# A change to a kernel

A Trainium2 kernel in raw Bass. Each change is traced through the code before it is run; then its result is given, and at the end why.

## The inputs

From the reference program:

~~~python
kernel_name = 'mk_seq_postln_d1_jaxref_r4_27f0d5'
~~~

The reference program's inputs, by name, type and shape:

~~~text
L0_attn_x: float32 [4, 2048, 256]
L0_attn_wq: float32 [256, 256]
L0_attn_wk: float32 [256, 256]
L0_attn_wv: float32 [256, 256]
L0_attn_wo: float32 [256, 256]
L0_ffn_r1_w: float32 [128, 262]
L0_ffn_r1_b: float32 [128]
L0_ffn_r2_w: float32 [32, 128]
L0_ffn_w_up: float32 [32, 1024, 256]
L0_ffn_w_down: float32 [32, 256, 512]
L0_ffn_a_up: float32 [16, 256, 256]
L0_ffn_a_down: float32 [16, 256, 128]
~~~

## The kernel

This version passes the check below. Parts that the changes do not touch are left out, as marked.

~~~python
from contextlib import ExitStack
import numpy as np
import concourse.bass as bass
from concourse import mybir
P = 128
HEADS = 4
HD = 64
D = 256
HID = 128
NSTAT = 6
E = 32
TOPK = 2
# ... lines 13 to 33 left out
def wait(eng, semaphore, value, passed):
    eng.wait_ge(semaphore, value)
    if not isinstance(value, int):
        eng.sem_inc(passed, 1)
ONE = 1
AHEAD = 4
PROBS_RING = 8
PT_RING = 4
CH = 512
def raw(ap):
    return ap.bitcast(F32)
# ... lines 45 to 64 left out
def attention_slots(tiles):
    units = [(t, h) for t in reversed(range(tiles)) for h in range(HEADS)]
    banks = [t // 4 + 1 for t, _ in units]
    chunks = [(u, c) for u, n in enumerate(banks) for c in range(n)]
# ... lines 69 to 77 left out
    at, made = 0, {}
    short = start[max(tiles - 4, 0)]
    late[0].append(("xt", 0, None))
    for s in range(tiles + 2):
        n = start[s + 1] - start[s] if s < tiles else 2
        rounds = ROUNDS if start[min(s, tiles)] < short else SHORT_ROUNDS
        for r, steps in enumerate(rounds):
            offset = r * (n - 1) // (len(rounds) - 1)
            at = min(max(at, start[min(s, tiles)] + offset), total + 2)
            for k, back in steps:
# ... lines 88 to 97 left out
                if k == "sums" or k.endswith("_read") and made[k[:-5], of, when] < at:
                    early[at].append((k, of, when))
                else:
                    made[k, of, when] = at
                    late[at].append((k, of, when))
    for s in range(2, tiles):
        late[start[s - 1] - 2].append(("q_split", s, None))
    aside = {k[:2] for k, at in made.items() if k[0] in ASIDE and at >= short}
# ... lines 106 to 120 stand in the diff
    def walk(i, more, main, step):
        def steps(items):
            for kind, s, when in items:
                if when == "carried":
                    if not is_first(i):
                        step(kind, s, i - 1, True)
                elif when is None or not more:
                    step(kind, s, i, more)
# ... lines 129 to 132 left out
    def is_first(i):
        return isinstance(i, int) and i == 0
    with ExitStack() as ctx:
        def sb(name, shape, dt=F32):
            return ctx.enter_context(nc.sbuf_tensor(name, shape, dt))
        def sem(name):
# ... lines 139 to 154 stand in the diff
        w_qkv = sb("w_qkv", [P, 2, 2, 3 * D], F32R)
        w_o = sb("w_o", [P, 2, 2, D], F32R)
        w_r1 = sb("w_r1", [P, 2, 2, HID], F32R)
        w_r1s = sb("w_r1s", [NSTAT, 2, HID], F32R)
        cos_sin = sb("cos_sin", [P, 2, NT, HD // 2])
        qk = sb("qk", [P, 2, 8, HD // 2, 2])
        products = sb("products", [P, 4, 8, HD // 2])
        roped = sb("roped", [P, 8, 2, HD // 2, 2])
        sums = sb("sums", [P, 2, HEADS, 4])
        norm_by = sb("norm_by", [P, 2, HEADS, 1])
        attn = sb("attn", [P, D])
        attn_t = sb("attn_t", [P, 2, 2, P], F32R)
        y = sb("y", [P, D])
        x1 = sb("x1", [P, 2, D + NSTAT])
        x1_t = sb("x1_t", [P, 2, 2, 2, P], F32R)
        x1_ts = sb("x1_ts", [NSTAT, 2, 2, P], F32R)
# ... lines 171 to 176 stand in the diff
        rstd = sb("rstd", [P, 1])
        powers_of = sb("powers_of", [P, 2])
        power = sb("power", [P, 3])
# ... lines 180 to 184 left out
        w_raw = probs[:].rearrange("p a b -> p (a b)")
# ... lines 186 to 189 left out
        xt_upper, xt_split, v_proj, v_copied = sem("xt_upper"), sem("xt_split"), sem("v_proj"), sem("v_copied")
        qk_proj, qk_copied, rope_mul, roped_ready = sem("qk_proj"), sem("qk_copied"), sem("rope_mul"), sem("roped_ready")
        roped_twice = sem("roped_twice")
        qt_turned, kt_turned, q_copied, k_upper, k_lower = (
            sem("qt_turned"), sem("kt_turned"), sem("q_copied"), sem("k_upper"), sem("k_lower"))
# ... lines 195 to 201 stand in the diff
        wo_done, resid_done, var_ready, rstd_ready, x1_ready = (
            sem("wo_done"), sem("resid_done"), sem("var_ready"), sem("rstd_ready"), sem("x1_ready"))
        abs_ready, moments_ready, stats_ready = sem("abs_ready"), sem("moments_ready"), sem("stats_ready")
        x1_turned, x1_upper, x1_split = sem("x1_turned"), sem("x1_upper"), sem("x1_split")
        hid_done, hid_copied = sem("hid_done"), sem("hid_copied")
        x1_stored = [sem(f"x1_stored{r}") for r in range(2)]
        pool_passed, sp_passed = sem("pool_passed_a"), sem("sp_passed_a")
        block = ctx.enter_context(nc.Block())
        W_O, W_R1, W_R1S, W_END = np.cumsum([2 * 3 * D, 2 * D, 2 * HID, HID]).tolist()
# ... lines 211 to 223 left out
        def _(sp):
            sp.dma_start(w_raw[:, 0:W_O], dram["w_qkv"]).then_inc(weights_loaded, 16)
            def load_xt(b, t, r, used):
                if used is not None:
                    wait(sp, xt_split, used, sp_passed)
                sp.dma_start(x_t[:, r], dram["x_t"][b, t]).then_inc(xt_loaded[r], 16)
            for t in range(2):
                load_xt(0, t, t, None)
            sp.dma_start(cos_sin[:], dram["cos_sin"]).then_inc(weights_loaded, 16)
            sp.dma_start(w_raw[:, W_O:W_R1], dram["w_o"]).then_inc(weights_loaded, 16)
            sp.dma_start(w_raw[:, W_R1:W_R1S], dram["w_r1"]).then_inc(weights_loaded, 16)
            sp.dma_start(w_raw[0:NSTAT, W_R1S:W_END], dram["w_r1s"]).then_inc(weights_loaded, 16)
            with sp.Fori(1, NT // 2) as j:
                for r in range(2):
                    load_xt(0, 2 * j + r, r, 2 * j + r - 1)
            def store(i, s):
                m = NT * i + s
                r = s % 2
                wait(sp, x1_ready, m + 1, sp_passed)
# ... lines 243 to 248 stand in the diff
                    if more:
                        load_xt(i + 1, t, s % 2, NT * (i + 1) + s - 1)
                    if s >= 2 or not is_first(i):
                        wait(sp, resid_done, ONE + NT * i + s - 1, sp_passed)
                    row = i * S + t * P
                    sp.dma_start(x_row[:, s % 2, :], dram["x"][bass.ds(row, P), :]).then_inc(xrow_loaded[s % 2], 16)
                    if s >= 2:
# ... lines 256 to 266 stand in the diff
                pe.sem_inc(semaphore, ONE)
            def three(out, parts_l, parts_r, start=True, stop=True):
                for n, (a, b) in enumerate(((0, 0), (0, 1), (1, 0))):
                    mm = pe.matmul(out, parts_l(a), parts_r(b), start=start and n == 0, stop=stop and n == 2)
                return mm
            def project(out, ring, cols):
                for c in range(2):
                    mm = three(out, lambda a: x_t_parts[:, ring, a, c, :], lambda b: w_qkv[:, b, c, cols],
                               start=c == 0, stop=c == 1)
                return mm
            def turn_heads(out, first):
                for h in range(HEADS):
                    mm = pe.transpose(out[:, h * P:(h + 1) * P],
# ... lines 280 to 283 left out
            def first_project(n, r, start=False):
                pe.wait_ge(xt_split, n + 1)
                if not start:
                    pe.wait_ge(qk_copied, ONE + n - 1)
                project(s_ps[:, r, :], r, slice(0, 2 * D)).then_inc(qk_proj, 1)
                if not start:
                    pe.wait_ge(v_copied, ONE + n - 1)
                project(s_ps[:, 2 + r, 0:D], r, slice(2 * D, 3 * D)).then_inc(v_proj, 1)
            def first_turn(n):
                pe.wait_ge(roped_twice, n + 1)
                pe.wait_ge(q_copied, ONE + n)
                turn_heads(t_ps[:, 0, :], 0).then_inc(qt_turned, 1)
                pe.wait_ge(k_lower, ONE + n)
                turn_heads(t_ps[:, 1, :], 4).then_inc(kt_turned, 1)
# ... lines 298 to 303 left out
            def body(i, more):
                reads, users = ([], []), [None, None]
                def claim(user, k, semaphore, value, beside=None):
# ... lines 307 to 310 left out
                    reads[a].append((semaphore, value))
                    users[a] = user
                def scores(g):
# ... lines 314 to 318 left out
                    lo, hi = keys(g)
                    out = s_ps[:, bank[g], 0:hi - lo]
                    pe.wait_ge(exp_done, ONE + CHUNKS * i + former[g])
                    diagonal = c == banks[u] - 1
                    for part_ in range(2):
                        mm = pe.matmul(out, q_parts[:, s % 2, part_, h, :], k_st[:, h, lo:hi],
                                       start=part_ == 0, stop=part_ == 1 and not diagonal)
                    if diagonal:
                        mm = pe.matmul(out[:, hi - lo - P:hi - lo], ident_b[:], causal[:], start=False, stop=True)
                    mm.then_inc(scores_ready, 1)
# ... lines 329 to 340 stand in the diff
                    mm.then_inc(probs_turned, 1)
                def multiply(g):
                    u, c = chunks[g]
# ... lines 344 to 356 stand in the diff
                        scores(g + AHEAD)
                    if g < CHUNKS:
                        turn(g)
                    for j in products_at[g] if g < CHUNKS + 2 else ():
                        multiply(j)
                def step(kind, k, i, more):
                    m, n = NT * i + k, NT * (i + 1) + k
                    if kind == "proj" and more:
                        claim("proj", k, qk_copied, ONE + n + 1)
                        pe.wait_ge(xt_split, n + 1)
                        project(misc("proj", k), k % 2, slice(0, 2 * D)).then_inc(qk_proj, 1)
                    elif kind == "v" and more:
                        claim("v", k, v_copied, ONE + n + 1, beside="ot")
                        project(misc("v", k)[:, D:2 * D], k % 2, slice(2 * D, 3 * D)).then_inc(v_proj, 1)
                    elif kind == "qt" and more:
                        claim("qt", k, q_copied, ONE + n + 1)
                        pe.wait_ge(roped_twice, n + 1)
                        turn_heads(misc("qt", k), 0).then_inc(qt_turned, 1)
                    elif kind == "kt" and more:
                        claim("kt", k, k_lower, ONE + n + 1)
                        turn_heads(misc("kt", k), 4).then_inc(kt_turned, 1)
                    elif kind == "ot":
                        claim("ot", k, attn_split, m + 1)
                        pe.wait_ge(attn_ready, ONE + m + 1)
                        for c in range(2):
                            mm = pe.transpose(m_ps[:, c * P:(c + 1) * P], attn[:, c * P:(c + 1) * P], ident[:])
                        mm.then_inc(attn_turned, 1)
                    elif kind == "wo":
                        claim("wo", k, resid_done, ONE + m + 1)
                        for c in range(2):
                            mm = three(m_ps[:, 0:D], lambda a: attn_t[:, a, c, :], lambda b: w_o[:, b, c, :],
                                       start=c == 0, stop=c == 1)
                        mm.then_inc(wo_done, 1)
                    elif kind == "x1t":
# ... lines 391 to 394 left out
                        pe.transpose(m_ps[0:NSTAT, 2 * P:3 * P], x1[:, k % 2, D:D + NSTAT], ident[:]).then_inc(x1_turned, 1)
# ... lines 396 to 403 left out
                pe.wait_ge(k_lower, ONE + NT * (i + 1))
                pe.wait_ge(v_copied, ONE + NT * (i + 1))
                for g in range(AHEAD):
                    scores(g)
                walk(i, more, main, step)
                for readers in reads:
                    for semaphore, value in readers:
                        pe.wait_ge(semaphore, value)
# ... lines 412 to 418 stand in the diff
                if not start:
                    act.wait_ge(v_proj, n - 1)
                act.copy(x_t_parts[:, r, 0], x_t[:, r]).then_inc(xt_upper, 1)
            def copy_qk(out_ps, n, r):
                act.wait_ge(qk_proj, n + 1)
                act.wait_ge(rope_mul, ONE + n - 1)
# ... lines 425 to 431 stand in the diff
            def copy_qt(out_ps, n, cols):
                act.wait_ge(qt_turned, n + 1)
                act.copy(q_t[:, :, cols], out_ps.rearrange("p (h d) -> p h d", h=HEADS)).then_inc(q_copied, 1)
            def copy_kt(out_ps, n, cols):
                act.wait_ge(kt_turned, ONE + n + 1)
                act.copy(k_st[:, :, cols], out_ps.rearrange("p (h d) -> p h d", h=HEADS)).then_inc(k_upper, 1)
            def first_project(n, r, t, start=False):
                if start:
                    act.wait_ge(qk_proj, 1)
                    act.copy(qk[:, 0].rearrange("p a b c -> p (a b c)"), s_ps[:, 0, :]).then_inc(qk_copied, 1)
# ... lines 442 to 462 left out
            def body(i, more):
                def exp(g):
# ... lines 465 to 467 left out
                    lo, hi = keys(g)
                    if c == 0:
                        act.wait_ge(max_ready, len(units) * i + u + 1)
                        if h == 0:
                            if s >= 2 or not is_first(i):
                                act.wait_ge(sums_read, ONE + NT * i + s - 1)
                    act.wait_ge(probs_turned, ONE + CHUNKS * i + max(g - PROBS_RING + 1, 0))
                    act.activation(probs[:, g % PROBS_RING, 0:hi - lo], s_ps[:, bank[g], 0:hi - lo], ACT.Exp,
                                   bias=neg_max[:, u % 8:u % 8 + 1], accum_out=sums[:, s % 2, h, c:c + 1])\
                       .then_inc(exp_done, 1)
                def copy(g):
# ... lines 479 to 485 stand in the diff
                        while expd[0] <= min(upto, CHUNKS - 1) and unit_end[expd[0]] <= scored:
# ... lines 487 to 493 stand in the diff
                    act.wait_ge(scores_ready, ONE + CHUNKS * i + first_chunk[HEADS * max(s - 1, 0)])
                    t = NT - 1 - s
                    act.copy(q_parts[:, s % 2, 0], q_t[:, :, t * P:(t + 1) * P]).then_inc(q_upper, 1)
                def step(kind, k, i, more):
                    m, n, t = NT * i + k, NT * (i + 1) + k, NT - 1 - k
                    cols = slice(t * P, (t + 1) * P)
# ... lines 500 to 505 left out
                    elif kind == "proj_read" and more:
                        copy_qk(misc("proj", k), n, k % 2)
                    elif kind == "v_read" and more:
                        copy_v(misc("v", k)[:, D:2 * D], n, t)
                    elif kind == "qt_read" and more:
                        copy_qt(misc("qt", k), n, cols)
                    elif kind == "kt_read" and more:
                        copy_kt(misc("kt", k), n, cols)
# ... lines 514 to 520 stand in the diff
                        act.wait_ge(stats_ready, ONE + m)
                        row = x1[:, k % 2, 0:D]
                        act.activation(squares[:], row, ACT.Square, accum_out=powers_of[:, 1:2])
                        act.activation(absolute[:], row, ACT.Abs).then_inc(abs_ready, 1)
                    elif kind == "x1t_read":
                        act.wait_ge(x1_turned, ONE + m + 1)
                        side = 1 - k % 2
                        act.copy(x1_t[:, 0, :, side], m_ps[:, 0:D].rearrange("p (a b) -> p a b", b=P))
# ... lines 529 to 535 stand in the diff
                exp(0)
                expd = [1]
                walk(i, more, main, step)
# ... lines 539 to 545 stand in the diff
            dve.memset(part[:], 1.0 / D).then_inc(consts_set, 1)
            dve.wait_ge(weights_loaded, 80)
            for parts, src in ((w_qkv, w_raw[:, 0:W_O]), (w_o, w_raw[:, W_O:W_R1]), (w_r1, w_raw[:, W_R1:W_R1S])):
# ... lines 549 to 551 left out
                dve.tensor_tensor(lower, src, raw(upper), ALU.subtract).then_inc(weights_split, 1)
            src = w_raw[0:NSTAT, W_R1S:W_END]
            dve.tensor_copy(w_r1s[:, 0, :], src).then_inc(weights_split, 1)
            dve.drain()
            dve.tensor_tensor(w_r1s[:, 1, :], src, raw(w_r1s[:, 0, :]), ALU.subtract).then_inc(weights_split, 1)
            def lower_k(out_ps, n, cols):
                dve.wait_ge(k_upper, n + 1)
                low = k_st[HD:P, :, cols]
                dve.tensor_tensor(low, out_ps[HD:P, :].rearrange("p (h d) -> p h d", h=HEADS), raw(low),
                                  ALU.subtract).then_inc(k_lower, 1)
            def rope(n, r, t):
                dve.drain()
                dve.wait_ge(qk_copied, ONE + n + 1)
                rope_products(dve, cos_sin, qk[:, r], products, t).then_inc(rope_mul, 1)
# ... lines 566 to 575 stand in the diff
                def maximum(g):
                    u, c = chunks[g]
                    lo, hi = keys(g)
                    dve.wait_ge(scores_ready, ONE + CHUNKS * i + g + 1)
                    ring = u % 8
                    single = banks[u] == 1
                    red = dve.tensor_reduce(neg_max[:, ring:ring + 1] if single else part_max[:, ring, c:c + 1],
                                            s_ps[:, bank[g], 0:hi - lo], AX.X, ALU.max, negate=single)
                    if c == banks[u] - 1 and not single:
                        dve.drain()
                        red = dve.tensor_reduce(neg_max[:, ring:ring + 1], part_max[:, ring, 0:banks[u]], AX.X,
# ... lines 587 to 603 stand in the diff
                        dve.wait_ge(exp_done, ONE + CHUNKS * i + first_chunk[HEADS * (k + 1)])
                        dve.tensor_reduce(norm_by[:, r], sums[:, r, :, 0:banks[HEADS * k]], AX.X, ALU.add)\
                           .then_inc(sums_read, 1)
                        dve.drain()
                        dve.reciprocal(norm_by[:, r], norm_by[:, r])
                        dve.drain()
# ... lines 610 to 617 stand in the diff
                                          raw(attn_t[:, 0]).rearrange("p a b -> p (a b)"), ALU.subtract)\
                           .then_inc(attn_split, 1)
                    elif kind == "wo_read":
                        dve.wait_ge(wo_done, m + 1)
                        if k % 2 == 0 and (k or not is_first(i)):
                            dve.wait_ge(hid_copied, ONE + NT // 2 * i + k // 2)
                        dve.wait_ge(xrow_loaded[r], 16 * (NT // 2 * i + k // 2 + 1))
                        dve.tensor_tensor(y[:], m_ps[:, 0:D], x_row[:, r, :], ALU.add).then_inc(resid_done, 1)
                        dve.drain()
                    elif kind == "ln":
# ... lines 628 to 631 left out
                        dve.tensor_scalar(mean_var[:, 2:3], mean_var[:, 1:2], LN_EPS, None, ALU.add).then_inc(var_ready, 1)
# ... lines 633 to 640 left out
                    elif kind == "stats":
# ... lines 642 to 648 left out
                        dve.scalar_tensor_tensor(junk[:], absolute[:], SPARSE_EPS, part[:].to_broadcast([P, D]),
                                                 ALU.is_lt, ALU.mult, accum_out=x1[:, r, D + 5:D + 6])
                        dve.drain()
                        dve.tensor_scalar(powers_of[:, 0:1], x1[:, r, D + 1:D + 2], D / (D - 1.0), None, ALU.mult)\
                           .then_inc(moments_ready, 1)
                    elif kind == "x1t_read":
                        dve.wait_ge(x1_upper, m + 1)
                        side = 1 - r
                        dve.tensor_tensor(x1_t[:, 1, :, side], m_ps[:, 0:D].rearrange("p (a b) -> p a b", b=P),
# ... lines 658 to 663 stand in the diff
                        lower_k(misc("kt", k), n, slice(t * P, (t + 1) * P))
                for g in range(AHEAD):
                    maximum(g)
                walk(i, more, main, step)
            batches(dve, body)
        @block.gpsimd
        def _(pool):
# ... lines 671 to 673 left out
            wait(pool, consts_set, 6, pool_passed)
# ... lines 675 to 679 left out
            def lower_xt(n, r):
                wait(pool, xt_upper, n + 1, pool_passed)
# ... lines 682 to 686 left out
            def body(i, more):
                def split_q(s):
                    t = NT - 1 - s
                    wait(pool, q_upper, NT * i + s + 1, pool_passed)
                    pool.tensor_tensor(q_parts[:, s % 2, 1], q_t[:, :, t * P:(t + 1) * P], raw(q_parts[:, s % 2, 0]),
                                       ALU.subtract).then_inc(q_split, 1)
                def main(g):
                    pass
                def step(kind, k, i, more):
# ... lines 696 to 700 left out
                    elif kind == "proj_read" and more and ("proj", k) not in aside:
                        wait(pool, qk_copied, ONE + n + 1, pool_passed)
                        wait(pool, kt_turned, ONE + n, pool_passed)
                        rope_products(pool, cos_sin, qk[:, k % 2], products, t).then_inc(rope_mul, 1)
                    elif kind == "rope" and more and ("proj", k) not in aside:
                        wait(pool, rope_mul, ONE + n + 1, pool_passed)
                        rope_sums(pool, products, roped).then_inc(roped_ready, 1)
                    elif kind == "ln":
                        wait(pool, var_ready, m + 1, pool_passed)
                        pool.tensor_tensor(rstd[:], mean_var[:, 2:3], power[:, 0:1], ALU.pow).then_inc(rstd_ready, 1)
                    elif kind == "stats":
                        wait(pool, moments_ready, m + 1, pool_passed)
                        wait(pool, abs_ready, m + 1, pool_passed)
# ... lines 714 to 719 left out
def rope_products(eng, cos_sin, qk, products, t):
    even, odd = (qk[:, :, :, a] for a in range(2))
    for a, (x, table) in enumerate(((even, 0), (odd, 1), (even, 1), (odd, 0))):
        f = cos_sin[:, table, t, :] if isinstance(t, int) else \
            cos_sin[:, table, bass.ds(t, 1), :].rearrange("p a b -> p (a b)")
        last = eng.tensor_tensor(products[:, a], x, f.unsqueeze(1).to_broadcast([P, 8, HD // 2]), ALU.mult)
    return last
# ... lines 727 to 737 stand in the diff
    SL = slot_token.shape[2]
    COLS = E * SL
    BITS = 30
    LOT = 8
    LOTS = NTT * TOPK // LOT
    assert TG % 4 == 0 and NTT % 16 == 0 and N <= 4096
    with ExitStack() as ctx:
        def sb(name, shape, dt=F32):
            return ctx.enter_context(nc.sbuf_tensor(name, shape, dt))
        def sem(name):
            return ctx.enter_context(nc.semaphore(name))
        ps = [ctx.enter_context(nc.psum_tensor(f"route_ps{b}", [P, 512], F32)) for b in range(8)]
        full = [P, TG, G, E]
        prob, work, hit1, hit2, routed = (sb(n, full) for n in ("prob", "work", "hit1", "hit2", "routed"))
        key_t, above, equal, count = (sb(n, [P, N]) for n in ("key_t", "above", "equal", "count"))
# ... lines 753 to 766 left out
        lane_at = sb("lane_at", [P, 2, LOT])
        col_eq = sb("col_eq", [P, 2, LOT, COLS])
        col_hot = sb("col_hot", [P, 2, LOT, 2, COLS])
# ... lines 770 to 775 stand in the diff
        cand = sb("cand", [P, 1])
        dropped = sb("dropped", [P, 1], I32)
        cnt = sb("cnt", [P, 4])
        cnt_r = sb("cnt_r", [P, 2], F32R)
        same_r = sb("same_r", [P, P], F32R)
        need = sb("need", [P, 1])
        offset = sb("offset", [P, 1])
        base_e = sb("base_e", [P, 1])
# ... lines 784 to 789 stand in the diff
        counted, summed = sem("counted"), sem("summed")
        slots_ready, slots_turned = sem("slots_ready"), sem("slots_turned")
        dest_ready, lane_copied, lane_even, lane_odd = sem("dest_ready"), sem("lane_copied"), sem("lane_even"), sem("lane_odd")
        col_ready, listed = sem("col_ready"), sem("listed")
        LISTED, ODD = 2, LOT // 2 + 1
        def at(tensor, n, width=1):
            return tensor[:].rearrange("p a b c -> p (a b c)")[:, bass.ds(n, width)]
        pool_passed, sp_passed = sem("pool_passed_b"), sem("sp_passed_b")
        block = ctx.enter_context(nc.Block())
        @block.sync
# ... lines 800 to 805 stand in the diff
        def _(pool):
            pool.memset(ident[:], 0.0).then_inc(cleared, 1)
            pool.memset(same_e[:], 0.0).then_inc(cleared, 1)
            pool.memset(before_g[:], 0.0).then_inc(cleared, 1)
            wait(pool, cleared, 3, pool_passed)
# ... lines 811 to 822 left out
            for m, ds_ in ((same_e, range(1 - G, G)), (before_g, range(1, G))):
                for d in ds_:
                    wait(pool, cleared, n, pool_passed)
# ... lines 826 to 829 left out
            wait(pool, dest_ready, 1, pool_passed)
            def lanes(b, r):
                wait(pool, listed, LISTED + b - 1, pool_passed)
                wait(pool, lane_odd, ODD + (LOT // 2) * (b - 1), pool_passed)
                pool.tensor_copy(lane_at[:, r], at(dest_lo, LOT * b, LOT)).then_inc(lane_copied, 1)
                wait(pool, lane_copied, ONE + b + 1, pool_passed)
# ... lines 836 to 840 left out
                    lanes(2 * j + r, r)
        CLEARED = 3 + (2 * G - 1) + (G - 1)
        @block.scalar
# ... lines 844 to 849 stand in the diff
            act.sem_inc(lane_odd, ODD)
            act.wait_ge(shifted, NTT // 16)
            flat = prob[:].rearrange("p a b c -> p (a b c)")
# ... lines 853 to 866 left out
        def _(pe):
            pe.wait_ge(loaded, 32)
            for b in range(NTT // 16):
                pe.wait_ge(gelu_done, G * (b + 1))
                for a in range(16):
                    q = 16 * b + a
                    tile = (q % G) * TG + q // G
                    mm = pe.matmul(ps[b][:, a * E:(a + 1) * E], hpre[:, tile * P:(tile + 1) * P], w_r2[:],
                                   start=True, stop=True)
                mm.then_inc(logits_done, 1)
            pe.wait_ge(consts, 1)
            pe.wait_ge(key_ready, 1)
            for j in range(TG):
                mm = pe.transpose(ps[4 + j // 4][:, (j % 4) * P:(j % 4 + 1) * P],
                                  routed[:, j].rearrange("p g e -> p (g e)"), ident[:])
                if j % 4 == 3:
                    mm.then_inc(key_turned, 1)
# ... lines 884 to 891 left out
            for j in range(TG):
                mm = pe.transpose(ps[4 + j // 4][:, (j % 4) * P:(j % 4 + 1) * P], count[:, j * P:(j + 1) * P], ident[:])
            mm.then_inc(slots_turned, 1)
            def lists(b, r, first=False, last=False):
                pe.wait_ge(col_ready, b + 1)
                for n in range(LOT):
# ... lines 898 to 901 left out
                    mm = pe.matmul(ps[0][:, 0:2 * COLS], lane_hot[:, r, n, :], col_hot[:, r, n].rearrange("p a b -> p (a b)"),
                                   start=first and n == 0, stop=last and n == LOT - 1, skip_group_check=True)
                mm.then_inc(listed, 1)
# ... lines 905 to 913 left out
        def _(dve):
# ... lines 915 to 919 left out
            for b in range(NTT // 16):
# ... lines 921 to 924 left out
                dve.tensor_tensor(rows(prob)[:, 16 * b:16 * (b + 1), :], logits,
                                  m1[:, 16 * b:16 * (b + 1)].unsqueeze(2).to_broadcast([P, 16, E]),
                                  ALU.subtract).then_inc(shifted, 1)
# ... lines 928 to 1069 left out
def experts(nc, dram, T, cap, slot_token, slot_weight, w_raw, w_loaded):
# ... lines 1071 to 1075 left out
    with ExitStack() as ctx:
        def sb(name, shape, dt=F32):
            return ctx.enter_context(nc.sbuf_tensor(name, shape, dt))
        def sem(name):
            return ctx.enter_context(nc.semaphore(name))
        up_ps = ctx.enter_context(nc.psum_tensor("up_ps", [P, 2, 2, 512], F32))
        y_ps = ctx.enter_context(nc.psum_tensor("y_ps", [P, 2, 512], F32))
        x_ps = ctx.enter_context(nc.psum_tensor("x_ps", [P, 2, 512], F32))
# ... lines 1084 to 1103 left out
        pool_passed, sp_passed = sem("pool_passed_c"), sem("sp_passed_c")
# ... lines 1105 to 1165 left out
        def _(pe):
            pe.wait_ge(ident_set, 1)
            def turn(e, r):
                pe.wait_ge(gathered[r], 16 * SL * (ring(e, r) + 1))
                pe.wait_ge(xe_split, e)
                for c in range(2):
                    for t, n in enumerate(slots):
                        mm = pe.transpose(x_ps[:, c, t * P:t * P + n], rows[0:n, r, t, c * P:(c + 1) * P], ident[0:n, 0:n])
                mm.then_inc(xe_turned, 1)
            def passes(o, left, right, start, stop):
                for n, (a, b) in enumerate(((0, 0), (0, 1), (1, 0))):
                    mm = pe.matmul(o, left(a), right(b), start=start and n == 0, stop=stop and n == 2)
                return mm
            def up(e, r):
                pe.wait_ge(w_split, PAIRS * (e + 1))
                pe.wait_ge(xe_split, e + 1)
                for p in range(PAIRS):
# ... lines 1183 to 1185 left out
                    for half in range(2):
                        for c in range(2):
# ... lines 1188 to 1191 left out
                            mm = passes(up_ps[:, ring_p, half, 0:cap], lambda a: w[:, r, a, col:col + P],
                                        lambda b: x_t[:, b, c, :], c == 0, c == 1)
                    mm.then_inc(pair_done, 1)
            def down(e, r):
                def add(t, p):
# ... lines 1197 to 1201 left out
                for t, p in order:
# ... lines 1203 to 1205 left out
                    mm = add(t, p)
# ... lines 1207 to 1254 left out
        def _(dve):
            dve.memset(raw(h_parts[:, :, :, cap:]), 0.0)
            def lower_w(e, r, p):
                dve.wait_ge(w_upper, PAIRS * e + p + 1)
                dve.tensor_tensor(columns(w[:, r, 1], p), columns(w_raw[:, r], p), columns(raw(w[:, r, 0]), p),
                                  ALU.subtract).then_inc(w_split, 1)
            def lower_x(e):
                dve.wait_ge(xe_upper, e + 1)
                dve.tensor_tensor(x_t[:, 1], x_ps[:, :, 0:cap], raw(x_t[:, 0]), ALU.subtract).then_inc(xe_split, 1)
# ... lines 1264 to 1266 left out
            def body(e, r, first, last):
                for p in range(PAIRS):
# ... lines 1269 to 1273 left out
                    dve.scalar_tensor_tensor(h[:, ring_p], silu[:, ring_p], factor, up_ps[:, ring_p, 1, 0:cap],
                                             ALU.mult, ALU.mult).then_inc(h_done, 1)
# ... lines 1276 to 1278 left out
                    dve.tensor_tensor(h_parts[:, 1, p, 0:cap], h[:, ring_p], raw(h_parts[:, 0, p, 0:cap]),
                                      ALU.subtract).then_inc(h_split, 1)
# ... lines 1281 to 1283 left out
def last_norm(nc, acc, out, NTT):
    A = 4
    RING = 5
    N = NTT // A
    src, dst = (x.rearrange("(n a p) d -> n p a d", a=A, p=P) for x in (acc, out))
    assert N >= RING
    with ExitStack() as ctx:
        def sb(name, shape, dt=F32):
            return ctx.enter_context(nc.sbuf_tensor(name, shape, dt))
        def sem(name):
            return ctx.enter_context(nc.semaphore(name))
# ... lines 1295 to 1306 left out
        pool_passed, sp_passed = sem("pool_passed_d"), sem("sp_passed_d")
        block = ctx.enter_context(nc.Block())
        @block.sync
        def _(sp):
            def store(n):
                wait(sp, normed, n + 1, sp_passed)
                sp.dma_start(dst[n], y[:, n % RING]).then_inc(stored[n % RING], 16)
            for n in range(N):
                if n >= RING:
                    store(n - RING)
                sp.dma_start(x[:, n % RING], src[n]).then_inc(loaded[n % RING], 16)
            for n in range(N - RING, N):
                store(n)
            for r in range(RING):
                sp.wait_ge(stored[r], 16 * len(range(r, N, RING)))
        @block.gpsimd
        def _(pool):
            pool.memset(power[:], -0.5).then_inc(power_set, 1)
            wait(pool, power_set, 1, pool_passed)
            for n in range(N):
                wait(pool, var_ready, n + 1, pool_passed)
# ... lines 1328 to 1340 left out
        def _(dve):
            def moments(n):
# ... lines 1343 to 1350 left out
                dve.tensor_scalar(var[:, r].unsqueeze(2), mean_var[:, r, :, 1:2], LN_EPS, None, ALU.add).then_inc(var_ready, 1)
            def shifts(n):
                r = n % RING
                dve.wait_ge(rstd_ready, n + 1)
                dve.scalar_tensor_tensor(shift[:, r].unsqueeze(2), mean_var[:, r, :, 0:1], -1.0, rstd[:, r].unsqueeze(2),
                                         ALU.mult, ALU.mult).then_inc(shift_ready, 1)
# ... lines 1357 to 1361 left out
def build(nc, dram, out, NB, NT):
    NTT = NB * NT
    T = NTT * P
    cap = 5 * T // (4 * E)
# ... lines 1366 to 1379 stand in the diff
    theta = np.array(THETA, np.uint32).view(np.float32)
    angle = (np.arange(NT * P, dtype=np.float32)[:, None] * theta).astype(np.float64)
    tables = np.stack([np.cos(angle), np.sin(angle)]) * HD ** -0.25
    return np.ascontiguousarray(tables.astype(np.float32).reshape(2, NT, P, HD // 2).transpose(2, 0, 1, 3))
def chunked(w):
    o, i = w.shape
    return np.ascontiguousarray(w.T.reshape(i // P, P, o).transpose(1, 0, 2)).reshape(P, -1)
def kernel(**inputs):
# ... lines 1388 to 1391 left out
    NB, S, _ = x.shape
    NT = S // P
# ... lines 1394 to 1410 left out
    dram = {k[3:]: nc.dram_tensor(k, v.shape, F32, kind="ExternalInput").ap() for k, v in arrays.items()}
# ... lines 1412 to 1415 left out
~~~

## The check

Each version is built for the chip and then run in the instruction-level simulator with its race detector on. The run must end, and the outputs must be finite and agree with the reference within bounds. A version can fail by a data race, a semaphore race, a deadlock, NaN or inf, wrong values, a read of memory that it has not written, or a refusal by the build. The simulator fills memory that was never written with NaN and refuses most reads of bytes that still belong to an earlier tile.

## Change 1, to the kernel above

~~~diff
--- before.py
+++ after.py
@@ -106,15 +106,12 @@
     bank = [g % AHEAD if g < short else (g - short) % (AHEAD - 1) for g in range(total)]
     former = [max([j + 1 for j in range(g) if bank[j] == bank[g]], default=0) for g in range(total)]
     return units, chunks, banks, products, early, late, aside, bank, former
-def attention(nc, dram, NB, NT, hpre):
+def attention(nc, dram, NB, NT):
     S = NT * P
     units, chunks, banks, products_at, early, late, aside, bank, former = attention_slots(NT)
     CHUNKS = len(chunks)
     first_chunk = np.concatenate([[0], np.cumsum(banks)]).tolist()
     assert CHUNKS % PROBS_RING == 0 and NT % 2 == 0
-    owner = [chunk_owner(banks[u], c, u) for u, c in chunks]
-    nth = [owner[:g].count(owner[g]) for g in range(CHUNKS)]
-    copies = [owner.count(e) for e in range(2)]
     def keys(g):
         u, c = chunks[g]
         return c * CH, min((c + 1) * CH, (units[u][0] + 1) * P)
@@ -139,16 +136,16 @@
             return ctx.enter_context(nc.semaphore(name))
         s_ps = ctx.enter_context(nc.psum_tensor("scores_ps", [P, AHEAD, CH], F32))
         t_ps = ctx.enter_context(nc.psum_tensor("probs_t_ps", [P, 2, CH], F32))
-        o_ps = ctx.enter_context(nc.psum_tensor("out_ps", [P, HEADS, HD], F32))
+        o_ps = ctx.enter_context(nc.psum_tensor("out_ps", [P, HEADS, 2 * HD], F32))
         m_ps = ctx.enter_context(nc.psum_tensor("misc_ps", [P, CH], F32))
         def misc(kind, s):
             return s_ps[:, AHEAD - 1, :] if (kind, s) in aside else m_ps[:]
         k_st = sb("k_st", [P, HEADS, S], F32R)
         q_t = sb("q_t", [P, HEADS, S])
         q_parts = sb("q_parts", [P, 2, 2, HEADS, P], F32R)
-        v_sb = sb("v_sb", [P, NT, HEADS, HD])
+        v_sb = sb("v_sb", [P, NT, HEADS, 2 * HD], F32R)
         probs = sb("probs", [P, PROBS_RING, CH])
-        probs_t = sb("probs_t", [P, PT_RING, CH])
+        probs_t = sb("probs_t", [P, PT_RING, 2, CH], F32R)
         x_t = sb("x_t", [P, 2, 2, P])
         x_t_parts = sb("x_t_parts", [P, 2, 2, 2, P], F32R)
         x_row = sb("x_row", [P, 2, D])
@@ -171,6 +168,7 @@
         absolute = sb("absolute", [P, D])
         junk = sb("junk", [P, D])
         squares = sb("squares", [P, D])
+        hidden = sb("hidden", [P, 2, 2 * P])
         part = sb("part", [P, 1])
         moments = sb("moments", [P, 12])
         mean_var = sb("mean_var", [P, 4])
@@ -195,7 +193,9 @@
         q_upper, q_split = sem("q_upper"), sem("q_split")
         scores_ready, max_ready, exp_done = sem("scores_ready"), sem("max_ready"), sem("exp_done")
         probs_turned, values_done = sem("probs_turned"), sem("values_done")
-        probs_copied = [sem(f"probs_copied_by_{e}") for e in ("vector", "scalar")]
+        probs_upper, probs_split = sem("probs_upper"), sem("probs_split")
+        hid_stored = [sem(f"hid_stored{r}") for r in range(2)]
+        v_upper = sem("v_upper")
         sums_read = sem("sums_read")
         attn_ready, attn_turned, attn_upper, attn_split = (
             sem("attn_ready"), sem("attn_turned"), sem("attn_upper"), sem("attn_split"))
@@ -243,6 +243,10 @@
                 row = i * S + (NT - 1 - s) * P
                 for to in ("x1", "acc"):
                     sp.dma_start(dram[to][bass.ds(row, P), :], x1[:, r, 0:D]).then_inc(x1_stored[r], 16)
+            def store_hidden(i, k):
+                wait(sp, hid_copied, ONE + NT // 2 * i + k // 2 + 1, sp_passed)
+                sp.dma_start(dram["hidden"][:, bass.ds((i * NT + NT - 1 - k) * P, 2 * P)], hidden[:, k // 2 % 2, :])\
+                  .then_inc(hid_stored[k // 2 % 2], 16)
             def body(i, more):
                 for s in range(NT):
                     t = NT - 1 - s
@@ -256,11 +260,19 @@
                         store(i, s - 2)
                     elif not is_first(i):
                         store(i - 1, NT - 2 + s)
+                    if s % 2 == 0:
+                        if s >= 4:
+                            store_hidden(i, s - 3)
+                        elif not is_first(i):
+                            store_hidden(i - 1, NT - 3 + s)
             batches(sp, body)
             for s in (NT - 2, NT - 1):
                 store(NB - 1, s)
+            for k in (NT - 3, NT - 1):
+                store_hidden(NB - 1, k)
             for r in range(2):
                 sp.wait_ge(x1_stored[r], 32 * (NT // 2) * NB)
+                sp.wait_ge(hid_stored[r], 16 * (NT // 4) * NB)
         @block.tensor
         def _(pe):
             for semaphore in (values_done, scores_ready, probs_turned, attn_turned, x1_turned, kt_turned):
@@ -329,12 +341,7 @@
                 def turn(g):
                     lo, hi = keys(g)
                     pe.wait_ge(exp_done, ONE + CHUNKS * i + g + 1)
-                    if g >= 2:
-                        o = owner[g - 2]
-                        pe.wait_ge(probs_copied[o], ONE + copies[o] * i + nth[g - 2] + 1)
-                    else:
-                        for o in range(2):
-                            pe.wait_ge(probs_copied[o], ONE + copies[o] * i)
+                    pe.wait_ge(probs_split, ONE + CHUNKS * i + max(g - 1, 0))
                     for a in range(lo, hi, P):
                         mm = pe.transpose(t_ps[:, g % 2, a - lo:a - lo + P],
                                           probs[:, g % PROBS_RING, a - lo:a - lo + P], ident[:])
@@ -344,13 +351,15 @@
                     t, h = units[u]
                     s = NT - 1 - t
                     lo, hi = keys(g)
-                    o = owner[g]
-                    pe.wait_ge(probs_copied[o], ONE + copies[o] * i + nth[g] + 1)
+                    pe.wait_ge(probs_split, ONE + CHUNKS * i + g + 1)
                     if h == 0 and c == 0:
                         pe.wait_ge(attn_ready, ONE + NT * i + s)
                     for a in range(lo, hi, P):
-                        mm = pe.matmul(o_ps[:, h, :], probs_t[:, g % PT_RING, a - lo:a - lo + P],
-                                       v_sb[:, a // P, h, :], start=a == 0, stop=a == t * P)
+                        at = slice(a - lo, a - lo + P)
+                        pe.matmul(o_ps[:, h, :], probs_t[:, g % PT_RING, 0, at], v_sb[:, a // P, h, :],
+                                  start=a == 0, stop=False)
+                        mm = pe.matmul(o_ps[:, h, 0:HD], probs_t[:, g % PT_RING, 1, at], v_sb[:, a // P, h, 0:HD],
+                                       start=False, stop=a == t * P)
                     mm.then_inc(values_done, 1)
                 def main(g):
                     if g + AHEAD < CHUNKS:
@@ -412,7 +421,7 @@
             batches(pe, body)
         @block.scalar
         def _(act):
-            for semaphore in (exp_done, hid_copied, qk_copied, v_copied, q_copied, probs_copied[1]):
+            for semaphore in (exp_done, hid_copied, qk_copied, q_copied):
                 act.sem_inc(semaphore, ONE)
             def upper_xt(n, r, loaded, start=False):
                 act.wait_ge(xt_loaded[r], loaded)
@@ -425,7 +434,7 @@
                 act.copy(qk[:, r].rearrange("p a b c -> p (a b c)"), out_ps).then_inc(qk_copied, 1)
             def copy_v(out_ps, n, t):
                 act.wait_ge(v_proj, n + 1)
-                act.copy(v_sb[:, t], out_ps.rearrange("p (h d) -> p h d", h=HEADS)).then_inc(v_copied, 1)
+                act.copy(v_sb[:, t, :, 0:HD], out_ps.rearrange("p (h d) -> p h d", h=HEADS)).then_inc(v_upper, 1)
             def copy_roped(n):
                 act.wait_ge(roped_ready, n + 1)
                 act.copy(roped[:, :, 1], roped[:, :, 0]).then_inc(roped_twice, 1)
@@ -479,7 +488,7 @@
                     lo, hi = keys(g)
                     act.wait_ge(probs_turned, ONE + CHUNKS * i + g + 1)
                     act.wait_ge(values_done, ONE + CHUNKS * i + max(g - PT_RING + 1, 0))
-                    act.copy(probs_t[:, g % PT_RING, 0:hi - lo], t_ps[:, g % 2, 0:hi - lo]).then_inc(probs_copied[1], 1)
+                    act.copy(probs_t[:, g % PT_RING, 0, 0:hi - lo], t_ps[:, g % 2, 0:hi - lo]).then_inc(probs_upper, 1)
                 unit_end = [g - c + banks[u] for g, (u, c) in enumerate(chunks)]
                 def main(g):
                     def exps(upto, scored):
@@ -487,7 +496,7 @@
                             exp(expd[0])
                             expd[0] += 1
                     exps(g + 2, g + AHEAD)
-                    if g < CHUNKS and owner[g] == 1:
+                    if g < CHUNKS:
                         copy(g)
                     exps(g + 1, g + AHEAD + 1)
                 def split_q(s):
@@ -514,7 +523,7 @@
                     elif kind == "ot_read":
                         act.wait_ge(attn_turned, ONE + m + 1)
                         if more and ("v", k) not in aside:
-                            act.wait_ge(v_proj, n + 1)
+                            act.wait_ge(v_copied, ONE + n + 1)
                         act.copy(attn_t[:, 0].rearrange("p a b -> p (a b)"), m_ps[:, 0:D]).then_inc(attn_upper, 1)
                     elif kind == "stats":
                         act.wait_ge(x1_ready, m + 1)
@@ -529,7 +538,10 @@
                         act.copy(x1_ts[:, 0, side], m_ps[0:NSTAT, D:D + P]).then_inc(x1_upper, 1)
                     elif kind == "hidden_read" and k % 2:
                         act.wait_ge(hid_done, NT // 2 * i + k // 2 + 1)
-                        act.copy(hpre[:, bass.ds((i * NT + t) * P, 2 * P)], m_ps[:, D:2 * D]).then_inc(hid_copied, 1)
+                        j = k // 2
+                        if j >= 2 or not is_first(i):
+                            act.wait_ge(hid_stored[j % 2], 16 * (NT // 4 * i + j // 2))
+                        act.copy(hidden[:, j % 2], m_ps[:, D:2 * D]).then_inc(hid_copied, 1)
                 act.wait_ge(q_copied, ONE + NT * (i + 1))
                 for s in range(2):
                     split_q(s)
@@ -539,7 +551,7 @@
             batches(act, body)
         @block.vector
         def _(dve):
-            for semaphore in (attn_ready, resid_done, k_lower, probs_copied[0], sums_read, rope_mul):
+            for semaphore in (attn_ready, resid_done, k_lower, v_copied, probs_split, sums_read, rope_mul):
                 dve.sem_inc(semaphore, ONE)
             dve.memset(power[:, 0:1], -0.5).then_inc(consts_set, 1)
             dve.memset(power[:, 1:3], 0.5).then_inc(consts_set, 1)
@@ -566,10 +578,16 @@
                 dve.drain()
                 dve.wait_ge(kt_turned, ONE + n)
                 rope_sums(dve, products, roped).then_inc(roped_ready, 1)
+            def lower_v(out_ps, n, t):
+                dve.wait_ge(v_upper, n + 1)
+                dve.tensor_tensor(v_sb[:, t, :, HD:2 * HD], out_ps.rearrange("p (h d) -> p h d", h=HEADS),
+                                  raw(v_sb[:, t, :, 0:HD]), ALU.subtract).then_inc(v_copied, 1)
             def first_tile(n, r):
                 rope(n + 1, 1 - r, n + 1)
+                lower_v(s_ps[:, 3 - r, 0:D], n + 1, n + 1)
                 lower_k(t_ps[:, 1, :], n, bass.ds(n * P, P))
             rope(0, 0, 0)
+            lower_v(s_ps[:, 2, 0:D], 0, 0)
             first_tiles(dve, first_tile)
             lower_k(t_ps[:, 1, :], NT - 1, slice((NT - 1) * P, NT * P))
             def body(i, more):
@@ -587,17 +605,17 @@
                                                 ALU.max, negate=True)
                     if c == banks[u] - 1:
                         red.then_inc(max_ready, 1)
-                def copy(g):
+                def lower_probs(g):
                     lo, hi = keys(g)
-                    dve.wait_ge(probs_turned, ONE + CHUNKS * i + g + 1)
-                    dve.wait_ge(values_done, ONE + CHUNKS * i + max(g - PT_RING + 1, 0))
-                    dve.tensor_copy(probs_t[:, g % PT_RING, 0:hi - lo], t_ps[:, g % 2, 0:hi - lo])\
-                       .then_inc(probs_copied[0], 1)
+                    dve.wait_ge(probs_upper, CHUNKS * i + g + 1)
+                    dve.tensor_tensor(probs_t[:, g % PT_RING, 1, 0:hi - lo], t_ps[:, g % 2, 0:hi - lo],
+                                      raw(probs_t[:, g % PT_RING, 0, 0:hi - lo]), ALU.subtract)\
+                       .then_inc(probs_split, 1)
                 def main(g):
                     if g + AHEAD < CHUNKS:
                         maximum(g + AHEAD)
-                    if g < CHUNKS and owner[g] == 0:
-                        copy(g)
+                    if g < CHUNKS:
+                        lower_probs(g)
                 def step(kind, k, i, more):
                     m, n, t, r = NT * i + k, NT * (i + 1) + k, NT - 1 - k, k % 2
                     if kind == "sums":
@@ -610,8 +628,13 @@
                     elif kind == "norm":
                         dve.wait_ge(values_done, ONE + CHUNKS * i + first_chunk[HEADS * (k + 1)])
                         dve.wait_ge(attn_turned, ONE + m)
-                        dve.tensor_tensor(attn[:].rearrange("p (h d) -> p h d", h=HEADS), o_ps[:],
-                                          norm_by[:, r].to_broadcast([P, HEADS, HD]), ALU.mult).then_inc(attn_ready, 1)
+                        heads = attn[:].rearrange("p (h d) -> p h d", h=HEADS)
+                        dve.tensor_copy(heads, o_ps[:, :, HD:2 * HD])
+                        dve.drain()
+                        dve.tensor_tensor(heads, o_ps[:, :, 0:HD], heads, ALU.add)
+                        dve.drain()
+                        dve.tensor_tensor(heads, heads, norm_by[:, r].to_broadcast([P, HEADS, HD]), ALU.mult)\
+                           .then_inc(attn_ready, 1)
                     elif kind == "ot_read":
                         dve.wait_ge(attn_upper, m + 1)
                         dve.tensor_tensor(attn_t[:, 1].rearrange("p a b -> p (a b)"), m_ps[:, 0:D],
@@ -658,6 +681,8 @@
                                           raw(x1_t[:, 0, :, side]), ALU.subtract)
                         dve.tensor_tensor(x1_ts[:, 1, side], m_ps[0:NSTAT, D:D + P], raw(x1_ts[:, 0, side]),
                                           ALU.subtract).then_inc(x1_split, 1)
+                    elif kind == "v_read" and more:
+                        lower_v(misc("v", k)[:, D:2 * D], n, t)
                     elif kind == "rope" and more and ("proj", k) in aside:
                         rope(n, r, t)
                     elif kind == "kt_read" and more:
@@ -727,11 +752,7 @@
 def rope_sums(eng, products, roped):
     eng.tensor_tensor(roped[:, :, 0, :, 0], products[:, 0], products[:, 1], ALU.subtract)
     return eng.tensor_tensor(roped[:, :, 0, :, 1], products[:, 2], products[:, 3], ALU.add)
-def chunk_owner(banks, c, u):
-    if banks == 1:
-        return u % 2
-    return 0 if c == 0 else 1
-def route(nc, dram, NTT, cap, hpre, slot_token, slot_weight, w_raw, w_loaded):
+def route(nc, dram, NTT, cap, slot_token, slot_weight, w_raw, w_loaded):
     G = P // E
     TG = NTT // G
     N = TG * P
@@ -770,6 +791,7 @@
         unit = sb("unit", [P, 1])
         key_b = sb("key_b", [P, N], BF16)
         passed_b = sb("passed_b", [P, N], BF16)
+        hpre = sb("hpre", [P, NTT * P])
         iota_p = sb("iota_p", [P, P])
         iota_c = sb("iota_c", [P, COLS])
         thr = sb("thr", [P, 1])
@@ -784,6 +806,7 @@
         base_i = sb("base_i", [P, 1], I32)
         empty = sb("empty", [P, COLS])
         tok_f = sb("tok_f", [P, COLS])
+        hid_loaded = [sem(f"hid_loaded{b}") for b in range(NTT // 16)]
         loaded, consts, cleared = sem("route_loaded"), sem("route_consts"), sem("route_cleared")
         gelu_done, logits_done, shifted, exped = sem("gelu_done"), sem("logits_done"), sem("shifted"), sem("exped")
         key_ready, key_turned, key_copied = sem("key_ready"), sem("key_turned"), sem("key_copied")
@@ -800,6 +823,10 @@
         def _(sp):
             sp.dma_start(w_r2[:], dram["w_r2"]).then_inc(loaded, 16)
             sp.dma_start(b_r1[:], dram["b_r1"]).then_inc(loaded, 16)
+            for b in range(NTT // 16):
+                for g in range(G):
+                    part = slice((g * TG + 4 * b) * P, (g * TG + 4 * b + 4) * P)
+                    sp.dma_start(hpre[:, part], dram["hidden"][:, part]).then_inc(hid_loaded[b], 16)
             for e in range(2):
                 load_weights(sp, dram, w_raw, w_loaded, e, 0, e)
         @block.gpsimd
@@ -844,6 +871,7 @@
         def _(act):
             act.wait_ge(loaded, 32)
             for b in range(NTT // 16):
+                act.wait_ge(hid_loaded[b], 16 * G)
                 for g in range(G):
                     part = hpre[:, (g * TG + 4 * b) * P:(g * TG + 4 * b + 4) * P]
                     act.activation(part, part, ACT.Gelu, bias=b_r1[:]).then_inc(gelu_done, 1)
@@ -1366,14 +1394,14 @@
     SL = -(-cap // P)
     for name in ("x1", "acc"):
         dram[name] = nc.dram_tensor(f"{name}_rows", (T, D), F32).ap()
+    dram["hidden"] = nc.dram_tensor("hidden_cols", (HID, T), F32).ap()
     with ExitStack() as ctx:
         slot_token = ctx.enter_context(nc.sbuf_tensor("slot_token", [P, E, SL], I32))
         slot_weight = ctx.enter_context(nc.sbuf_tensor("slot_weight", [P, E, SL], F32))
         w_loaded = [ctx.enter_context(nc.semaphore(f"w_loaded{r}")) for r in range(2)]
-        hpre = ctx.enter_context(nc.sbuf_tensor("hpre", [P, T], F32))
-        attention(nc, dram, NB, NT, hpre)
+        attention(nc, dram, NB, NT)
         w_raw = ctx.enter_context(nc.sbuf_tensor("w_raw", [P, 2, W], F32))
-        route(nc, dram, NTT, cap, hpre, slot_token, slot_weight, w_raw, w_loaded)
+        route(nc, dram, NTT, cap, slot_token, slot_weight, w_raw, w_loaded)
         experts(nc, dram, T, cap, slot_token, slot_weight, w_raw, w_loaded)
     last_norm(nc, dram["acc"], out, NTT)
 def rope_tables(NT):
~~~

### Trace

1. The diff, hunk by hunk.
- `attention` loses `hpre`, and `owner`, `nth`, `copies` go.
- `o_ps` becomes [P, 4, 128]. `v_sb` and `probs_t` double and become F32R.
- New `hidden` buffer, `probs_upper`, `probs_split`, `hid_stored[2]`, `v_upper`.
- SP: `store_hidden` and final waits. PE: `turn` and `multiply` waits, two matmuls per block.
- ACT: `copy_v` signals `v_upper`, `copy` runs for every g, `ot_read` waits `v_copied`, hidden goes to the ring.
- DVE: `lower_v`, `lower_probs`, a three-op `norm`, and ONE for `v_copied` and `probs_split`.
- `route` owns `hpre`, loads it from `dram["hidden"]`, and ACT waits `hid_loaded[b]`.

2. PSUM. `o_ps` is 4·128·4 = 2048 bytes, one bank. With `s_ps` 4, `t_ps` 2 and `m_ps` 1 the total is 8 banks.

3. Accumulation. The first matmul, `start=a == 0`, covers 128 columns of head h. The second covers `0:HD` with `start=False`. Columns 0:64 collect PuVu + PlVu; columns 64:128 collect PuVl. Does a later head's start damage an earlier one? The Trainium skill's PSUM page says the start clears bits over the bank, not data, so a finished head keeps its sum, provided heads are multiplied in order; `products_at` is filled in lines left out. The stop lands on a sub-range only, but `scores` already closes a wide group with a 128-column matmul. Both operands are F32R, written as F32R by ACT and DVE.

4. `t_ps` and `probs_t` rings. `turn(0)` and `turn(1)` wait ONE + CHUNKS·i, so all earlier batches are lowered. `turn(2)` waits one more, which is chunk 0, the last user of slot 0. `turn(10)` waits 9, so chunk 8. DVE signals only after ACT's copy, because `lower_probs` waits `probs_upper` at CHUNKS·i + g + 1. Hence ACT and DVE never read one `t_ps` bank together. For slot g%4, ACT waits `values_done` at max(g-3, 0), which is `multiply(g-4)`; DVE's write of the lower half follows ACT's.

5. Cycle among the engines at trip g? PE issues `scores(g+4)`, then `turn(g)`. DVE does `maximum(g+4)` before `lower_probs(g)`. ACT runs `exps(g+2, g+4)`, whose maxima ended in DVE's trip g-1, then copies g, then runs `exps(g+1, g+5)`, whose last maximum precedes `lower_probs(g)`. `multiply(g)` waits `lower_probs(g)`. No wait here points forward; the exact lag of `products_at` is not printed.

6. Semaphore owners. `v_copied` loses ACT's ONE and gains DVE's; all its increments now come from DVE. `probs_split` likewise. `probs_upper` and `v_upper` start at 0 and their waits carry no ONE. Counts agree.

7. V in the first tiles. `lower_v(s_ps[:, 2, 0:D], 0, 0)` takes tile 0. `first_tile(n, r)` takes tile n+1 from bank 3-r, which is PE's `2 + r` for ring 1-r. PE's reuse waits `v_copied` ONE+n-1, now after DVE's read too. The batch opens with `v_copied` at ONE + NT·(i+1), so all lower halves exist. Does indexing `v_sb[:, t, ...]` with a loop value build? `copy_v` indexes the same axis with its own t; its callers for these tiles are left out, so this stays open.

8. V in later batches. Overwriting `v_sb[:, t]` follows `v_proj`, issued by PE after that tile's products if the schedule places it there; PE matmuls complete in order. DVE's half follows ACT's through `v_upper`.

9. `m_ps` shared by `v` (columns D:2D) and `ot` (0:D). One bank, so ACT reading `ot` while DVE reads `v` would be a collision. `act.wait_ge(v_copied, ONE + n + 1)` prevents it: DVE has finished v of that k. The danger is the opposite: if ACT or DVE meets `ot_read` k before `v_read` k, ACT waits for a DVE lowering that needs a later `copy_v` (or DVE sits on `attn_upper`), and the kernel hangs. The removed `v_proj` wait would be redundant if `v_read` came first on ACT, which is mildly worrying. `ROUNDS` is left out, so neither order is shown. No printed line makes the hang.

10. `norm`. `tensor_copy` takes one PSUM source; the add takes one PSUM and one SBUF source, within the one-PSUM-input rule. Drains separate the dependent ops. `attn_turned` is still awaited before `attn` is written, and PE's next use of `o_ps` waits `attn_ready`, which the last op raises.

11. Hidden ring. With NT = 16 (`sums` has room for 4 banks per unit), odd k = 1..15 gives j = 0..7. SP at s = 4, 6, ..., 14 stores k = 1, 3, ..., 11; the next batch's s = 0 and 2 store 13 and 15; the tail stores them for the last batch. That is four per ring per batch, matching `16 * (NT // 4) * NB`. ACT at j = 2 waits `hid_stored[0]` 16·(4i+1): j = 0 stored. At j = 0 of batch i it waits 16·4i, all earlier ones. The last, j = 7, waits 4i+3. At most one DMA per slot is in flight, so the count is unambiguous.

12. Does SP block itself? At s it waits for hidden s-3 before fetching `x_row` s+1. Steps run over `tiles + 2` slots, so tile s-3 appears to finish by about slot s-1, earlier than consumers of the s+1 loads. The neighbouring `store(i, s-2)` waits for a younger tile, though only for `x1_ready`. The columns `(i * NT + NT - 1 - k) * P`, 2P wide, equal the former `hpre` columns.

13. Route. For each b, four DMAs of 4 tiles raise `hid_loaded[b]` by 64, and ACT waits 16·G = 64 before Gelu in place. Over all b the slices fill TG tiles per group. SP has drained `hid_stored` before leaving attention, so DRAM holds the data.

14. Space at S = 2048. `v_sb` grows 16 KiB, `probs_t` 8 KiB and `hidden` adds 2 KiB, while `hpre` of 4T bytes leaves attention. The printed buffers come to roughly 200 KiB of about 208, the margin being more than 5 KiB. Route's total is unchanged.

15. Weighing. No fault follows from the printed lines. The riskiest access is DVE's second read of V in the shared `m_ps` bank; `act.wait_ge(v_copied, ONE + n + 1)` closes the collision, and the remaining risk is a deadlock if the unseen round order puts `ot_read` first. The forecast is a pass, with a hang as the chief alternative.

Verdict before the run: it passes the check (chance of passing: 72 in 100).

### Result

The version passed the check. It also gave the right result on a Trainium2 chip.

## Why change 1 passed

A near version failed with a data race:

~~~text
PsumBankConflict: PSUM bank conflict (core 0): DVE READ(misc_ps) and the earlier Activation READ(misc_ps) both use PSUM bank 7, partitions 0-31, and nothing orders them: the earlier instruction is Activation instruction #155 and engine DVE is only synchronized with Activation instructions through #154.
Prior Instruction I-11531 : ACT TensorCopy wait:S[v_proj]>=17 out=[dt.float32r@attn_t_set:[[512, 128], [1, 256]]] in=[dt.float32@misc_ps_set:[[512, 128], [1, 256]]]  update:S[attn_upper]++1
[cut]
~~~

From that version to this one:

~~~diff
--- before.py
+++ after.py
@@ -524,5 +524,5 @@
                         act.wait_ge(attn_turned, ONE + m + 1)
                         if more and ("v", k) not in aside:
-                            act.wait_ge(v_proj, n + 1)
+                            act.wait_ge(v_copied, ONE + n + 1)
                         act.copy(attn_t[:, 0].rearrange("p a b -> p (a b)"), m_ps[:, 0:D]).then_inc(attn_upper, 1)
                     elif kind == "stats":
~~~

Once V is split, ACT copies `misc("v", k)[:, D:2 * D]` into the upper part, and DVE reads the same columns again in `lower_v` to make the lower part. When `("v", k)` is not in `aside`, those columns lie in `m_ps`, where `ot` occupies `0:D`, so ACT's `attn_t` copy uses the same bank. The code closes this with `act.wait_ge(v_copied, ONE + n + 1)`. DVE now raises `v_copied` when it finishes reading, and supplies its initial ONE. The new wait also covers the old one: `lower_v` waits `v_upper`, and `copy_v` waits `v_proj`.

The near version waited only for `v_proj`, which says that PE has written V. Its message shows the ACT copy into `attn_t` with `S[v_proj]>=17`, unordered with a DVE read of `misc_ps`. The DVE line of the message is cut, but the one line that differs makes ACT wait for `v_copied`, which `lower_v` raises, and the race is gone. If NT is 16, 17 is n + 1 for i = 0, k = 0. The deciding rule is in the message and on the Trainium skill's PSUM page: two engines must not use one bank and quadrant at once, even for reads on disjoint columns. In the kernel before the change ACT alone read V there, so ACT's own order sufficed. The near version was not run on a chip.

The trace in hindsight. Step 9 decided it: it named the two reads in one bank and the line that orders them. Step 9 left open whether ACT might meet `ot_read` before `v_read`; the pass removes the hang for the order built, and the near message agrees, since DVE was already synchronized through Activation #154, just before the `attn_t` copy. The pass also settles the loop index in step 7. Steps 3, 5, 8, 9 and 12 leaned on schedule lines left out; step 12's slot lag was an estimate. In step 14 the large printed attention buffers recount to 200752 bytes at S = 2048, about 196 KiB, which agrees with the rough total.

To carry over. When a change gives a second engine a read of a shared PSUM bank, check that other engines' accesses to the same bank and quadrant are ordered with the new read, by waiting for the new reader's completion or by the new reader waiting for theirs, not only behind the write that fed it, even where the columns are disjoint.
